# Placement of the node-degree matmuls in the TensorE stream of the first graph layer, and the waits around them

A Trainium2 kernel in raw Bass, reviewed for correctness before it was run.

## The reference

~~~python
import numpy as np
import jax
import jax.numpy as jnp
def _softmax(x, axis=-1):
    return jax.nn.softmax(x, axis=axis)
def _gelu(x):
    return jax.nn.gelu(x, approximate=True)
def _silu(x):
    return jax.nn.silu(x)
def _sigmoid(x):
    return jax.nn.sigmoid(x)
def _layernorm(x, axis=-1, eps=1e-05):
    m = jnp.mean(x, axis=axis, keepdims=True)
    v = jnp.var(x, axis=axis, keepdims=True)
    return (x - m) / jnp.sqrt(v + eps)
def _scatter_add(tgt, idx, src, axis=0):
    return tgt.at[idx].add(src)
def _segment_sum(src, seg, n):
    return jax.ops.segment_sum(src, seg, n)
kernel_name = 'mk_gnn_resnorm_d4_gnn_r32_22ccdc'
def setup_inputs(seed: int=0):
    np.random.seed(seed)
    _w = jnp.asarray
    def _rec_inputs():
        import jax
        import jax.numpy as jnp
        _gk = jax.random.key(seed)
        x = -0.0002928 + 1 * jax.random.normal(jax.random.fold_in(_gk, 1), (512, 256), jnp.float32)
        _s = jax.random.randint(jax.random.fold_in(_gk, 2), (4096,), 0, 512, jnp.int32)
        _d = jax.random.randint(jax.random.fold_in(_gk, 3), (4096,), 0, 512, jnp.int32)
        _loop = jnp.arange(512, dtype=jnp.int32)
        src = jnp.concatenate([_s, _d, _loop])
        dst = jnp.concatenate([_d, _s, _loop])
        _o = jnp.argsort(dst, stable=True)
        src = src[_o]
        dst = dst[_o]
        edge_type_8 = jax.random.randint(jax.random.fold_in(_gk, 13), (8704,), 0, 8, jnp.int32)
        edge_weight = jax.random.uniform(jax.random.fold_in(_gk, 14), (8704,), jnp.float32, 0.0, 1)
        node_type_4 = jax.random.randint(jax.random.fold_in(_gk, 15), (512,), 0, 4, jnp.int32)
        return (x, src, dst, edge_type_8, edge_weight, node_type_4)
    x, src, dst, edge_type_8, edge_weight, node_type_4 = _rec_inputs()
    def _L0_gnn_setup():
        import jax, jax.numpy as jnp
        import numpy as np
        N_NODES = 512
        N_EDGES = 8192
        D_IN = 256
        D_OUT = 256
        key = jax.random.key(seed)
        k1, k2, k3, k4 = jax.random.split(key, 4)
        x = jax.random.normal(k1, (N_NODES, D_IN), dtype=jnp.float32)
        edge_index = jax.random.randint(k2, (2, N_EDGES), 0, N_NODES, dtype=jnp.int64)
        limit = float(np.sqrt(6.0 / (D_IN + D_OUT)))
        W = jax.random.uniform(k3, (D_OUT, D_IN), minval=-limit, maxval=limit, dtype=jnp.float32)
        B = jax.random.normal(k4, (D_OUT, D_IN), dtype=jnp.float32) * 0.02
        return {'x': x, 'edge_index': edge_index, 'W': W, 'B': B}
    _L0_gnn_all = _L0_gnn_setup()
    _L0_gnn_in = {k: v for k, v in _L0_gnn_all.items() if k in ('W', 'B')}
    del _L0_gnn_all
    def _L1_gnn_setup():
        import jax, jax.numpy as jnp
        import numpy as np
        N_NODES = 50000
        N_EDGES = 25000
        F_IN = 256
        F_OUT = 64
        HEADS = 4
        LEAKY_ALPHA = 0.2
        key = jax.random.key(seed)
        ks = jax.random.split(key, 8)
        x = jax.random.normal(ks[0], (N_NODES, F_IN), dtype=jnp.float32)
        W = jax.random.normal(ks[1], (HEADS, F_IN, F_OUT), dtype=jnp.float32) * 0.05
        a_self = jax.random.normal(ks[2], (HEADS, F_OUT), dtype=jnp.float32) * 0.05
        a_neigh = jax.random.normal(ks[3], (HEADS, F_OUT), dtype=jnp.float32) * 0.05
        bias = jnp.zeros((HEADS, F_OUT), dtype=jnp.float32)
        adj_val = jnp.ones((N_EDGES,), dtype=jnp.float32)
        edge_row = jax.random.randint(ks[4], (N_EDGES,), 0, N_NODES, dtype=jnp.int32)
        edge_col = jax.random.randint(ks[5], (N_EDGES,), 0, N_NODES, dtype=jnp.int32)
        return {'x': x, 'W': W, 'a_self': a_self, 'a_neigh': a_neigh, 'bias': bias, 'adj_val': adj_val, 'edge_row': edge_row, 'edge_col': edge_col}
    _L1_gnn_all = _L1_gnn_setup()
    _L1_gnn_in = {k: v for k, v in _L1_gnn_all.items() if k in ('W', 'a_self', 'a_neigh', 'bias')}
    del _L1_gnn_all
    def _L2_gnn_setup():
        import jax, jax.numpy as jnp
        import numpy as np
        ALPHA = 0.2
        N_NODES = 3125
        N_EDGES = 50000
        NFEAT = 256
        HID = 64
        NHEADS = 4
        def _gat_head(x, src, dst, Wh, ah, n_nodes):
            hid = Wh.shape[1]
            h = x @ Wh
            h = jnp.where(jnp.isnan(h), 0.0, h)
            a1, a2 = (ah[0, :hid], ah[0, hid:])
            alpha_src = h @ a1
            alpha_dst = h @ a2
            s = alpha_src[src] + alpha_dst[dst]
            e = jnp.exp(-jax.nn.leaky_relu(s, ALPHA))
            e = jnp.where(jnp.isnan(e), 0.0, e)
            rowsum = jax.ops.segment_sum(e, src, num_segments=n_nodes)
            hp = jax.ops.segment_sum(e[:, None] * h[dst], src, num_segments=n_nodes)
            hp = jnp.where(jnp.isnan(hp), 0.0, hp)
            hp = hp / rowsum[:, None]
            hp = jnp.where(jnp.isnan(hp), 0.0, hp)
            return jax.nn.elu(hp)
        key = jax.random.key(seed)
        k1, k2, k3, k4 = jax.random.split(key, 4)
        x = jax.random.normal(k1, (N_NODES, NFEAT), dtype=jnp.float32)
        edge_index = jax.random.randint(k2, (2, N_EDGES), 0, N_NODES, dtype=jnp.int64)
        W = jax.random.normal(k3, (NHEADS, NFEAT, HID), dtype=jnp.float32) * (1.414 * np.sqrt(2.0 / (NFEAT + HID)))
        a = jax.random.normal(k4, (NHEADS, 1, 2 * HID), dtype=jnp.float32) * (1.414 * np.sqrt(2.0 / (1 + 2 * HID)))
        return {'x': x, 'edge_index': edge_index, 'W': W, 'a': a}
    _L2_gnn_all = _L2_gnn_setup()
    _L2_gnn_in = {k: v for k, v in _L2_gnn_all.items() if k in ('W', 'a')}
    del _L2_gnn_all
    def _L3_gnn_setup():
        import jax, jax.numpy as jnp
        import numpy as np
        N_NODES = 625
        N_EDGES = 10000
        IN_DIM = 256
        OUT_DIM = 256
        N_HEADS = 4
        D_K = OUT_DIM // N_HEADS
        N_NTYPES = 4
        N_RELS = 8
        SQRT_DK = float(np.sqrt(D_K))
        def _typed_matmul(x, W, node_type):
            all_t = jnp.einsum('ni,tio->tno', x, W)
            return all_t[node_type, jnp.arange(x.shape[0])]
        key = jax.random.key(seed)
        ks = jax.random.split(key, 12)
        xav = lambda k, shape, fan: jax.random.normal(k, shape, jnp.float32) * (1.0 / np.sqrt(fan))
        return {'h': jax.random.normal(ks[0], (N_NODES, IN_DIM), jnp.float32), 'k_linears': xav(ks[1], (N_NTYPES, IN_DIM, OUT_DIM), IN_DIM), 'q_linears': xav(ks[2], (N_NTYPES, IN_DIM, OUT_DIM), IN_DIM), 'v_linears': xav(ks[3], (N_NTYPES, IN_DIM, OUT_DIM), IN_DIM), 'a_linears': xav(ks[4], (N_NTYPES, OUT_DIM, OUT_DIM), OUT_DIM), 'relation_att': xav(ks[5], (N_RELS, N_HEADS, D_K, D_K), D_K), 'relation_msg': xav(ks[6], (N_RELS, N_HEADS, D_K, D_K), D_K), 'relation_pri': jnp.ones((N_RELS, N_HEADS), jnp.float32), 'skip': jnp.ones((N_NTYPES,), jnp.float32), 'node_type': jax.random.randint(ks[7], (N_NODES,), 0, N_NTYPES), 'etype': jnp.sort(jax.random.randint(ks[8], (N_EDGES,), 0, N_RELS)), 'row_idx': jax.random.randint(ks[9], (N_EDGES,), 0, N_NODES), 'col_idx': jax.random.randint(ks[10], (N_EDGES,), 0, N_NODES)}
    _L3_gnn_all = _L3_gnn_setup()
    _L3_gnn_in = {k: v for k, v in _L3_gnn_all.items() if k in ('k_linears', 'q_linears', 'v_linears', 'a_linears', 'relation_att', 'relation_msg', 'relation_pri', 'skip')}
    del _L3_gnn_all
    return {'x': x, 'src': src, 'dst': dst, 'edge_type_8': edge_type_8, 'edge_weight': edge_weight, 'node_type_4': node_type_4, 'L0_gnn_W': _L0_gnn_in['W'], 'L0_gnn_B': _L0_gnn_in['B'], 'L1_gnn_W': _L1_gnn_in['W'], 'L1_gnn_a_self': _L1_gnn_in['a_self'], 'L1_gnn_a_neigh': _L1_gnn_in['a_neigh'], 'L1_gnn_bias': _L1_gnn_in['bias'], 'L2_gnn_W': _L2_gnn_in['W'], 'L2_gnn_a': _L2_gnn_in['a'], 'L3_gnn_k_linears': _L3_gnn_in['k_linears'], 'L3_gnn_q_linears': _L3_gnn_in['q_linears'], 'L3_gnn_v_linears': _L3_gnn_in['v_linears'], 'L3_gnn_a_linears': _L3_gnn_in['a_linears'], 'L3_gnn_relation_att': _L3_gnn_in['relation_att'], 'L3_gnn_relation_msg': _L3_gnn_in['relation_msg'], 'L3_gnn_relation_pri': _L3_gnn_in['relation_pri'], 'L3_gnn_skip': _L3_gnn_in['skip']}
def reference(x, src, dst, edge_type_8, edge_weight, node_type_4, L0_gnn_W, L0_gnn_B, L1_gnn_W, L1_gnn_a_self, L1_gnn_a_neigh, L1_gnn_bias, L2_gnn_W, L2_gnn_a, L3_gnn_k_linears, L3_gnn_q_linears, L3_gnn_v_linears, L3_gnn_a_linears, L3_gnn_relation_att, L3_gnn_relation_msg, L3_gnn_relation_pri, L3_gnn_skip):
    import jax
    import jax.numpy as jnp
    def _L0_gnn_ref(x, edge_index, W, B):
        import jax, jax.numpy as jnp
        import numpy as np
        N_NODES = 512
        N_EDGES = 8192
        D_IN = 256
        D_OUT = 256
        N = x.shape[0]
        src = edge_index[0]
        dst = edge_index[1]
        A = jnp.zeros((N, N), dtype=x.dtype).at[dst, src].set(1.0)
        deg = jnp.bincount(dst, length=N).astype(x.dtype)
        inv_deg = 1.0 / jnp.where(deg == 0, 1.0, deg)
        propagated = inv_deg[:, None] * (A @ x)
        return propagated @ W.T + x @ B.T
    def _L1_gnn_ref(x, W, a_self, a_neigh, bias, adj_val, edge_row, edge_col):
        import jax, jax.numpy as jnp
        import numpy as np
        N_NODES = 50000
        N_EDGES = 25000
        F_IN = 256
        F_OUT = 64
        HEADS = 4
        LEAKY_ALPHA = 0.2
        N = x.shape[0]
        feats = jnp.einsum('nf,hfo->hno', x, W)
        s_self = jnp.einsum('hno,ho->hn', feats, a_self)
        s_neigh = jnp.einsum('hno,ho->hn', feats, a_neigh)
        z = s_self[:, edge_row] + s_neigh[:, edge_col]
        e = jnp.where(z > 0, z, LEAKY_ALPHA * z) * adj_val[None, :]
        def seg_softmax(e_h):
            m = jax.ops.segment_max(e_h, edge_row, num_segments=N)
            ex = jnp.exp(e_h - m[edge_row])
            s = jax.ops.segment_sum(ex, edge_row, num_segments=N)
            return ex / s[edge_row]
        alpha = jax.vmap(seg_softmax)(e)
        def aggregate(alpha_h, feat_h):
            return jax.ops.segment_sum(alpha_h[:, None] * feat_h[edge_col], edge_row, num_segments=N)
        out = jax.vmap(aggregate)(alpha, feats) + bias[:, None, :]
        out = jnp.transpose(out, (1, 0, 2)).reshape(N, -1)
        return jax.nn.relu(out)
    def _L2_gnn_ref(x, edge_index, W, a):
        import jax, jax.numpy as jnp
        import numpy as np
        ALPHA = 0.2
        N_NODES = 3125
        N_EDGES = 50000
        NFEAT = 256
        HID = 64
        NHEADS = 4
        def _gat_head(x, src, dst, Wh, ah, n_nodes):
            hid = Wh.shape[1]
            h = x @ Wh
            h = jnp.where(jnp.isnan(h), 0.0, h)
            a1, a2 = (ah[0, :hid], ah[0, hid:])
            alpha_src = h @ a1
            alpha_dst = h @ a2
            s = alpha_src[src] + alpha_dst[dst]
            e = jnp.exp(-jax.nn.leaky_relu(s, ALPHA))
            e = jnp.where(jnp.isnan(e), 0.0, e)
            rowsum = jax.ops.segment_sum(e, src, num_segments=n_nodes)
            hp = jax.ops.segment_sum(e[:, None] * h[dst], src, num_segments=n_nodes)
            hp = jnp.where(jnp.isnan(hp), 0.0, hp)
            hp = hp / rowsum[:, None]
            hp = jnp.where(jnp.isnan(hp), 0.0, hp)
            return jax.nn.elu(hp)
        n_nodes = x.shape[0]
        src, dst = (edge_index[0], edge_index[1])
        outs = [_gat_head(x, src, dst, W[h], a[h], n_nodes) for h in range(W.shape[0])]
        out = jnp.concatenate(outs, axis=1)
        return jax.nn.elu(out)
    def _L3_gnn_ref(h, k_linears, q_linears, v_linears, a_linears, relation_att, relation_msg, relation_pri, skip, node_type, etype, row_idx, col_idx):
        import jax, jax.numpy as jnp
        import numpy as np
        N_NODES = 625
        N_EDGES = 10000
        IN_DIM = 256
        OUT_DIM = 256
        N_HEADS = 4
        D_K = OUT_DIM // N_HEADS
        N_NTYPES = 4
        N_RELS = 8
        SQRT_DK = float(np.sqrt(D_K))
        def _typed_matmul(x, W, node_type):
            all_t = jnp.einsum('ni,tio->tno', x, W)
            return all_t[node_type, jnp.arange(x.shape[0])]
        n = h.shape[0]
        k = _typed_matmul(h, k_linears, node_type).reshape(n, N_HEADS, D_K)
        q = _typed_matmul(h, q_linears, node_type).reshape(n, N_HEADS, D_K)
        v = _typed_matmul(h, v_linears, node_type).reshape(n, N_HEADS, D_K)
        q_att = jnp.einsum('nhd,rhde->rnhe', q, relation_att)
        v_msg = jnp.einsum('nhd,rhde->rnhe', v, relation_msg)
        aw_q_edge = q_att[etype, col_idx]
        msg_edge = v_msg[etype, row_idx]
        attn_score = jnp.sum(aw_q_edge * k[row_idx], axis=-1)
        score = attn_score * (relation_pri[etype] / SQRT_DK)
        m = jax.ops.segment_max(score, col_idx, num_segments=n)
        ex = jnp.exp(score - m[col_idx])
        denom = jax.ops.segment_sum(ex, col_idx, num_segments=n)
        alpha = ex / denom[col_idx]
        agg = jax.ops.segment_sum(alpha[..., None] * msg_edge, col_idx, num_segments=n)
        agg = agg.reshape(n, OUT_DIM)
        out = _typed_matmul(agg, a_linears, node_type)
        out = jax.nn.sigmoid(skip)[node_type][:, None] * out
        return out
    edge_index = jnp.stack([src, dst])
    x = _layernorm(x + _L0_gnn_ref(x, edge_index, L0_gnn_W, L0_gnn_B), axis=-1)
    x = _layernorm(x + _L1_gnn_ref(x, L1_gnn_W, L1_gnn_a_self, L1_gnn_a_neigh, L1_gnn_bias, edge_weight, src, dst), axis=-1)
    x = _layernorm(x + _L2_gnn_ref(x, edge_index, L2_gnn_W, L2_gnn_a), axis=-1)
    x = _layernorm(x + _L3_gnn_ref(x, L3_gnn_k_linears, L3_gnn_q_linears, L3_gnn_v_linears, L3_gnn_a_linears, L3_gnn_relation_att, L3_gnn_relation_msg, L3_gnn_relation_pri, L3_gnn_skip, node_type_4, edge_type_8, src, dst), axis=-1)
    return x
_drawn_inputs = setup_inputs
def setup_inputs(seed=0):
    import zlib
    import numpy as np
    out = dict(_drawn_inputs(seed))
    spreads = {'L1_gnn_bias': (0.0, 0.1), 'L3_gnn_relation_pri': (1.0, 0.2), 'L3_gnn_skip': (1.0, 0.6)}
    factors = {'edge_weight': 3.443, 'L1_gnn_a_self': 4.403}
    for name, (base, spread) in spreads.items():
        noise = np.random.default_rng([zlib.crc32(name.encode()), seed]).standard_normal(out[name].shape)
        drawn = base * np.exp(spread * noise) if base else spread * noise
        out[name] = jnp.asarray(drawn.astype(out[name].dtype))
    for name, factor in factors.items():
        out[name] = (out[name] * factor).astype(out[name].dtype)
    return out
~~~

## The kernel before

This version passed the check below.

Parts that the change does not touch are left out, as marked.

~~~python
import concourse.bass as bass
from concourse import mybir
from contextlib import ExitStack
N = 512
E = 8704
D = 256
H = 4
DK = D // H
RELS = 8
TYPES = 4
P = 128
NB = N // P
KC = D // P
EC = E // P
TILES = EC + NB
W1 = 4 + D
W3 = 2 * D
BANK = 512
HALVES = 18
UN = 8
HALF = UN // 2
assert HALVES == TILES // HALF and EC % UN == HALF
BIG = 2.0 ** 100
EPS = 1e-5
SPREAD = (0, 1, 6, 7)
SPARE = (6, 7, 1, 2, 3, 6, 7, 1)
EARLY = 20
def gnn_kernel(nc, x_in, src_in, dst_in, etype_in, ew_in, ntype_in, w0_in, b0_in, w1_in, aself_in, aneigh_in,
# ... lines 29 to 31 left out
    ALU = mybir.AluOpType
    ACT = mybir.ActivationFunctionType
    X = mybir.AxisListType.X
    ctx = ExitStack()
    with ctx:
        def sb(name, shape, dt):
            return ctx.enter_context(nc.sbuf_tensor(name, shape, dt))
        def sem(name):
            return ctx.enter_context(nc.semaphore(name))
        slots_src = nc.dram_tensor("slots_src", (P * TILES, 4), f32, kind="Internal").ap()
        slots_dst = nc.dram_tensor("slots_dst", (P * TILES, 4), f32, kind="Internal").ap()
        table1 = nc.dram_tensor("table1", (N, W1), f32, kind="Internal").ap()
        table3 = nc.dram_tensor("table3", (RELS * N, W3), f32, kind="Internal").ap()
# ... lines 45 to 82 left out
        msgD = part(28960, 2048).rearrange("p (a r w) -> p a r w", r=RELS, a=2)
        count = part(31008, 2048).rearrange("p (b n) -> p b n", b=NB)
        w1x = part(33056, 528).rearrange("p (c w) -> p c w", c=KC)
        w2x = part(33584, 528).rearrange("p (c w) -> p c w", c=KC)
# ... lines 87 to 93 left out
        LATE = 20768 // W3
# ... lines 95 to 100 left out
        onesb = sb("onesb", [P, P], bf16)
        ones_f = sb("ones_f", [P, 72], f32)
        zerob = sb("zerob", [P, W1], bf16)
        iota16 = sb("iota16", [P, N], f16)
# ... lines 105 to 137 left out
        PS = ctx.enter_context(nc.psum_tensor("PS", [P, 8, BANK], f32))
# ... lines 139 to 159 left out
        bx_done = sem("xB_done")
        count_moved = sem("counts_moved")
        adj_ready = sem("adjacency_ready")
        ax_done = sem("adj_x_done")
# ... lines 164 to 187 left out
        wide_ready = sem("spread_scores_moved")
        wide_used = sem("spread_scores_halved")
        max_ready = sem("node_maxima_ready")
        maxe_done = sem("maxima_on_edges")
        diff_ready = sem("differences_ready")
        exp_ready = sem("exponentials_ready")
        message_ready = sem("messages_ready")
        hotf_ready = sem("hotf_ready")
        summed = sem("messages_summed")
        sums_done = sem("sums_done")
        wx_ready = sem("weight_vectors_ready")
        h_done = sem("h_done")
        spread2_done = sem("source_scores_spread")
        h_moved = sem("h_moved")
        pexp_ready = sem("pair_exp_ready")
        pmin_ready = sem("pair_minima_for_pool")
        pw_by_pool = sem("pair_weights_by_pool")
        pw_ready = sem("pair_weights_ready")
        hpT_done = sem("pair_sumsT_done")
        hpT_moved = sem("pair_sumsT_moved")
        hp_done = sem("pair_sums_done")
        elu_in = sem("elu_arguments_ready")
        elu_exp = sem("elu_exp_ready")
        xm_ready = sem("typed_x_ready")
        kv_done = sem("keys_values_done")
        kv_moved = sem("keys_values_moved")
        q_done = sem("queries_done")
        q_split = sem("queries_split")
        rel_done = sem("relation_products_done")
        rel_moved_a = sem("relation_products_moved_act")
        rel_moved_v = sem("relation_products_moved_dve")
        t3_written = [sem(f"table3_written{k}") for k in range(2)]
        skip_in_s = sem("skip_exp_ready")
        am_ready = sem("typed_sums_ready")
        o_done = sem("output_products_done")
        out_written = sem("output_written")
        block = ctx.enter_context(nc.Block())
        def turns(engine, first, end):
            with engine.Fori(first, end) as i:
                yield i
        def pair_weights_done(engine, n):
            engine.wait_ge(pw_by_pool if n % 2 else pw_ready, n // 2 + 1)
        @block.sync
        def _(sp):
            for k, a in enumerate((src_in, dst_in, etype_in)):
                sp.dma_start(edges_i[:, k, :], a.rearrange("(p j) -> p j", p=P)).then_inc(loads["edges"], 16)
            sp.dma_start(edge_w, ew_in.rearrange("(p j) -> p j", p=P)).then_inc(loads["edges"], 16)
            sp.dma_start(x[:, :, :], x_in.rearrange("(b p) f -> p b f", p=P)).then_inc(loads["x"], 16)
            sp.dma_start(w0_nat, w0_in.rearrange("(b p) i -> p b i", p=P)).then_inc(loads["w0"], 16)
            sp.dma_start(b0_nat, b0_in.rearrange("(b p) i -> p b i", p=P)).then_inc(loads["w0"], 16)
            for c in range(KC):
                sp.dma_start(w1x[:, c, 4:4 + D].rearrange("p (h o) -> p h o", h=H),
                             w1_in[:, c * P:(c + 1) * P, :].rearrange("h p o -> p h o")).then_inc(loads["w1"], 16)
                sp.dma_start(w2x[:, c, 0:D].rearrange("p (h o) -> p h o", h=H),
                             w2_in[:, c * P:(c + 1) * P, :].rearrange("h p o -> p h o")).then_inc(loads["w2"], 16)
            sp.dma_start(abc[:, 0, :], aneigh_in.rearrange("(o h) f -> o (h f)", o=1).broadcast_to([P, D])).then_inc(loads["w1"], 16)
            sp.dma_start(abc[:, 1, :], aself_in.rearrange("(o h) f -> o (h f)", o=1).broadcast_to([P, D])).then_inc(loads["w1"], 16)
            sp.dma_start(abc[:, 2:4, :], a2_in.rearrange("h o f -> o (h f)").broadcast_to([P, 2 * D])).then_inc(loads["w2"], 16)
            sp.dma_start(bias1[:, :], bias1_in.rearrange("(o h) f -> o (h f)", o=1).broadcast_to([P, D])).then_inc(loads["w1"], 16)
            sp.wait_ge(pool_step, 7)
            for h in range(H):
                a, s = h // 2, (h % 2) * DK
                sp.dma_start(att_nat[s:s + DK, :, a, s:s + DK], att_in[:, h, :, :].rearrange("r d e -> d r e")).then_inc(loads["rel"], 16)
                sp.dma_start(msgD[s:s + DK, a, :, s:s + DK], msg_in[:, h, :, :].rearrange("r d e -> d r e")).then_inc(loads["rel"], 16)
            sp.dma_start(pri_bc, pri_in.rearrange("(o r) h -> o (r h)", o=1).broadcast_to([P, RELS * H])).then_inc(loads["rel"], 16)
            sp.dma_start(alin[:, :, :, :], alin_in.rearrange("t (c p) o -> p t c o", p=P)).then_inc(loads["alin"], 16)
            sp.dma_start(type_row, ntype_in.rearrange("(o n) -> o n", o=1).broadcast_to([P, N])).then_inc(loads["types"], 16)
            with nc.allow_non_contiguous_dma(reason="512 types, once"):
                sp.dma_start(types_i, ntype_in.rearrange("(b p) -> p b", p=P)).then_inc(loads["types"], 16)
            sp.dma_start(skip_e[:, 0, :], skip_in.rearrange("(o n) -> o n", o=1).broadcast_to([P, TYPES])).then_inc(loads["types"], 16)
            for g, table in ((0, slots_src), (1, slots_dst)):
                if g == 1:
                    for b in range(NB):
                        sp.wait_ge(feat_moved, b + 1)
                        sp.dma_start(table1[b * P:(b + 1) * P, :], feat1[:, b, 0:W1]).then_inc(table1_written[b], 16)
                for u in range(4):
                    sp.wait_ge(scattered[g][u], 16 * (EC // 4))
                sp.dma_start(slots[g][:, :, :], table.rearrange("(p t) w -> p t w", p=P)).then_inc(slots_loaded[g], 16)
            sp.wait_ge(hotf_ready, HALVES)
            for k, a in enumerate((klin_in, qlin_in, vlin_in)):
                sp.dma_start(kqv[:, k, :, :, :], a.rearrange("t (c p) o -> p t c o", p=P)).then_inc(loads["kqv"], 16)
            t3 = table3.rearrange("(r b p) w -> p b r w", p=P, b=NB)
            for b in range(NB):
                sp.wait_ge(rel_moved_a, 4 * (b + 1))
                sp.wait_ge(rel_moved_v, 4 * (b + 1))
                sp.dma_start(t3[:, b, :, :], stage[:, b % 2, :, :]).then_inc(t3_written[b % 2], 16)
            sp.wait_ge(x_ready, 4 * NB)
            sp.dma_start(out.rearrange("(b p) f -> p b f", p=P), x[:, :, :]).then_inc(out_written, 16)
            sp.wait_ge(out_written, 16)
        @block.gpsimd
        def _(pool):
            pool.memset(identf[:, :], 0.0).then_inc(pool_step, 1)
            pool.memset(empty[:, :, :], 0.0).then_inc(pool_step, 1)
            pool.memset(before[:, :], 0.0).then_inc(pool_step, 1)
            pool.wait_ge(pool_step, 3)
            pool.memset(empty[:, :, 0], -1.0).then_inc(pool_step, 1)
            pool.affine_select(out=identf[:, :], in_=identf[:, :], compare_op=ALU.not_equal, fill=1.0, base=0,
                               pattern=[[-1, P]], channel_multiplier=1).then_inc(pool_step, 1)
            pool.affine_select(out=before[:, :], in_=before[:, :], compare_op=ALU.is_ge, fill=1.0, base=0,
                               pattern=[[-1, P]], channel_multiplier=1).then_inc(fixed, 1)
            pool.memset(onesb[:, :], 1.0).then_inc(fixed, 1)
            pool.memset(minus_one_f, -1.0).then_inc(fixed, 1)
            pool.memset(small[:, 104:105].bitcast(bf16), -1.0).then_inc(fixed, 1)
            pool.memset(ones_f[:, :], 1.0).then_inc(fixed, 1)
            pool.memset(zerob[:, :], 0.0).then_inc(fixed, 1)
            pool.iota(iota16[:, :], pattern=[[1, N]], base=0, channel_multiplier=0,
                      allow_small_or_imprecise_dtypes=True).then_inc(fixed, 1)
            pool.iota(tile_at[:, :], pattern=[[P, TILES]], base=0, channel_multiplier=0,
                      allow_small_or_imprecise_dtypes=True).then_inc(fixed, 1)
            pool.wait_ge(pool_step, 5)
            pool.tensor_copy(identb[:, :], identf[:, :]).then_inc(fixed, 1)
            pool.tensor_scalar(bigI[:, :], identf[:, :], BIG, None, ALU.mult).then_inc(fixed, 1)
            for table in (slots_src, slots_dst):
                pool.dma_start(table.rearrange("(p t) w -> p t w", p=P), empty[:, :, :]).then_inc(prefilled, 16)
            for nat in (att_nat, msgD):
                pool.memset(nat, 0.0).then_inc(pool_step, 1)
            def scatter(g, table, j):
                if j >= 4:
                    pool.wait_ge(scattered[g][j % 4], 16 * (j // 4))
                pool.indirect_dma_start(out=table, out_offset=bass.IndirectOffsetOnAxis(ap=address[g][:, j:j + 1], axis=0),
                                        in_=payload[g][:, j, :], in_offset=None).then_inc(scattered[g][j % 4], 16)
            def gather(g, table, rows, t):
                if t >= 4:
                    pool.wait_ge(gathered[g][t % 4], 16 * (t // 4))
                pool.indirect_dma_start(out=rows[:, t, :], out_offset=None, in_=table,
                                        in_offset=bass.IndirectOffsetOnAxis(ap=slots[g][:, t, 1:2].bitcast(u32), axis=0))\
                    .then_inc(gathered[g][t % 4], 16)
            pool.wait_ge(prefilled, 32)
            pool.wait_ge(address_ready, 1)
            for j in range(EC):
                scatter(0, slots_src, j)
            pool.wait_ge(address_ready, 2)
            for j in range(EARLY):
                scatter(1, slots_dst, j)
            pool.wait_ge(slots_loaded[0], 16)
            for b in range(NB):
                pool.wait_ge(table1_written[b], 16)
            for t in range(TILES):
                gather(0, table1, rows1, t)
            for j in range(EARLY, EC):
                scatter(1, slots_dst, j)
            for n in range(1, NB * H, 2):
                pool.wait_ge(pmin_ready, n // 2 + 1)
                pool.tensor_tensor(pair_w[:, n // H, n % H, :], exp_ring[:, n % 4, 0, :], countT[:, n // H, :], ALU.mult).then_inc(pw_by_pool, 1)
            pool.wait_ge(slots_loaded[1], 16)
            pool.wait_ge(t3_written[0], 32)
            pool.wait_ge(t3_written[1], 32)
            for t in range(TILES):
                if t == LATE:
                    pool.wait_ge(q_split, 2)
                gather(1, table3, rows3, t)
            def target_hotf(i, first):
                for half in range(2):
                    if not first:
                        pool.wait_ge(summed, i * UN + (half * HALF + HALF - UN + TILES))
                    for u in range(half * HALF, half * HALF + 2):
                        ins = pool.tensor_scalar(hotf[:, u, :], iota16[:, 0:P], slots[1][:, i * UN + u, 0:1], None, ALU.is_equal)
                    ins.then_inc(hotf_ready, 1)
            pool.wait_ge(max_ready, 2)
            target_hotf(0, True)
            for i in range(1, TILES // UN):
                target_hotf(i, False)
        @block.tensor
        def _(pe):
            def blocks_of(g, t0):
                return nc.values_load_multi_w_load_instructions(
                    block_of[g][0:1, bass.ds(t0, HALF)], engines=(mybir.EngineType.PE,), min_val=0, max_val=NB - 1,
                    skip_runtime_bounds_check_because="a sum of three comparisons, each 0 or 1")[1]
            def transposes(source, banks, done, waits=()):
                for c in range(KC):
                    for b in range(NB):
                        last = nc.tensor.transpose(PS[:, banks[c], b * P:(b + 1) * P], source[:, b, c * P:(c + 1) * P], identf[:, :])
                    last.then_inc(done, 1)
            def group_prefix(bank):
                nc.tensor.matmul(PS[:, bank, 0:4], before[:, :], small[:, 0:2].bitcast(bf16), start=True, stop=True)
                nc.tensor.matmul(PS[:, bank, 4:8], onesb[:, :], small[:, 0:2].bitcast(bf16), start=True, stop=True).then_inc(prefix_done, 1)
            pe.wait_ge(fixed, 10)
            pe.wait_ge(totals_ready, 1)
            group_prefix(4)
            def count_turn(i, first, n=UN):
                for u in range(n):
                    pe.wait_ge(hots_ready, i * UN + (u + 1))
                    for b in range(NB):
                        ins = nc.tensor.matmul(PS[:, b, :], hot_ring[:, u, 0, b * P:(b + 1) * P], hot_ring[:, u, 1, :],
                                               start=(first and u == 0), stop=(n < UN and u == n - 1), skip_group_check=True)
                    ins.then_inc(hots_used, 1)
            count_turn(0, True)
            for i in turns(pe, 1, EC // UN):
                count_turn(i, False)
            count_turn(EC // UN, False, EC % UN)
            pe.wait_ge(loads["x"], 16)
            transposes(x, (5, 6), prep_done)
            pe.wait_ge(loads["w0"], 32)
            for nat, bank in ((w0_nat, 7), (b0_nat, 4)):
                if bank == 4:
                    pe.wait_ge(address_ready, 1)
                for c in range(KC):
                    for b in range(KC):
                        last = nc.tensor.transpose(PS[:, bank, c * D + b * P:c * D + (b + 1) * P], nat[:, b, c * P:(c + 1) * P], identf[:, :])
                last.then_inc(prep_done, 1)
            pe.wait_ge(count_moved, NB)
            for d in range(NB):
                for b in range(NB):
                    nc.tensor.matmul(PS[:, 2, d:d + 1], count[:, b, d * P:(d + 1) * P], ones_f[:, 0:1], start=(b == 0), stop=(b == NB - 1))
            pe.wait_ge(totals_ready, 2)
            group_prefix(3)
            pe.wait_ge(prep_moved, 4)
            for b in range(NB):
                for c in range(KC):
                    last = nc.tensor.matmul(PS[:, 6 + b // 2, (b % 2) * D:(b % 2 + 1) * D], xT[:, c, b * P:(b + 1) * P], b0T[:, c, :],
                                            start=(c == 0), stop=(c == KC - 1))
            last.then_inc(bx_done, 1)
            pe.wait_ge(adj_ready, NB)
            for c in range(KC):
                for b in range(NB):
                    last = nc.tensor.matmul(PS[:, 4 + c, :], x[:, b, c * P:(c + 1) * P], adj[:, b, :], start=(b == 0), stop=(b == NB - 1))
                last.then_inc(ax_done, 1)
            pe.wait_ge(ax_moved, 2)
            for b in range(NB):
                for c in range(KC):
                    last = nc.tensor.matmul(PS[:, b // 2, (b % 2) * D:(b % 2 + 1) * D], axT[:, c, b * P:(b + 1) * P], w0T[:, c, :],
                                            start=(c == 0), stop=(c == KC - 1))
                if b % 2:
                    last.then_inc(l0_done, 1)
            def source_masks():
                for i in range(TILES // UN):
                    pe.wait_ge(hot_src_ready, i + 1)
                    if i >= 2:
                        pe.wait_ge(hotT_src_moved, i - 1)
                    for u in range(UN):
                        last = nc.tensor.transpose(PS[:, 6 + i % 2, :].bitcast(bf16)[:, u * P:(u + 1) * P], hot_src[:, i * UN + u, :], identb[:, :])
                    last.then_inc(hotT_src_done, 1)
            def mask_group(q, first=False):
                for half in range(2):
                    pe.wait_ge(hotm1_ready, q + half + 1)
                    if not first:
                        pe.wait_ge(hotT_moved, q + (half - 1))
                    for u in range(HALF):
                        last = nc.tensor.transpose(PS[:, half, :].bitcast(bf16)[:, u * P:(u + 1) * P], hotm1[:, half * HALF + u, :], identb[:, :])
                    last.then_inc(hotT_done, 1)
            pe.wait_ge(x_ready, NB)
            transposes(x, (4, 5), xT_done)
            pe.wait_ge(xT_moved, 2)
            pe.wait_ge(wx_ready, 4 * KC)
            for b in range(NB):
                for c in range(KC):
                    last = nc.tensor.matmul(PS[:, b, 0:264], xT[:, c, b * P:(b + 1) * P], w1x[:, c, :], start=(c == 0), stop=(c == KC - 1))
                last.then_inc(feat_done, 1)
            source_masks()
            pe.wait_ge(feat_moved, NB)
            def for_later_layers():
                pe.wait_ge(loads["rel"], 16 * 9)
                for n in range(4):
                    for k in range(4):
                        last = nc.tensor.transpose(PS[:, SPARE[n], k * P:(k + 1) * P], att_nat[:, (n % 2) * 4 + k, n // 2, :], identf[:, :])
                    last.then_inc(att_done, 1)
                for d in range(NB):
                    if d >= 1:
                        pe.wait_ge(att_moved, 8 * d)
                    for b in range(NB):
                        last = nc.tensor.transpose(PS[:, SPARE[4 + d], b * P:(b + 1) * P], count[:, b, d * P:(d + 1) * P], identf[:, :])
                    last.then_inc(cT_done, 1)
            def edge_layer(g):
                bi = g * TILES // UN
                def near(s):
                    half = s % 2
                    if g == 1:
                        block = blocks_of(g, s * HALF)
                        if s >= 2:
                            pe.wait_ge(near_used, HALVES + 2 * (s - 1))
                    elif s >= 2:
                        pe.wait_ge(near_used, s - 1)
                    for u in range(HALF):
                        t = s * HALF + u
                        if g == 0:
                            dst = PS[:, 2 + half, u * H:(u + 1) * H]
                        else:
                            dst = PS[:, 2 + half * 2 + u // 2, (u % 2) * D:(u % 2 + 1) * D]
                        for k in range(3):
                            rhs = self3[:, k, t, :] if g == 0 else parts3[:, k, bass.ds(block[u], 1), :].rearrange("p o w -> p (o w)")
                            last = nc.tensor.matmul(dst, hotT[:, t, :], rhs, start=(k == 0), stop=(k == 2), skip_group_check=True)
                        if u == HALF - 1 or (g == 1 and u % 2):
                            last.then_inc(near_done, 1)
                def spread(s):
                    pe.wait_ge(score_ready, g * HALVES + s + 1)
                    for u in range(HALF):
                        if s > 0 and u % 2 == 0:
                            pe.wait_ge(wide_ready, 2 * (g * HALVES + s - 1) + u // 2 + 1)
                        t, r = s * HALF + u, (s % 2) * HALF + u
                        bank = PS[:, SPREAD[u], :].rearrange("p (h e) -> p h e", h=H)
                        if g == 0:
                            nc.tensor.matmul(bank, hot_src[:, t, :], bigI[:, :].unsqueeze(1).broadcast_to([P, H, P]), start=True, stop=False,
                                             skip_group_check=True)
                        else:
                            nc.tensor.matmul(bank, bigI[:, :], hotT[:, t, :].unsqueeze(1).broadcast_to([P, H, P]), start=True, stop=False,
                                             skip_group_check=True)
                            nc.tensor.matmul(PS[:, SPREAD[u], :], bigI[:, :], minus_one.broadcast_to([P, BANK]), start=False, stop=False,
                                             skip_group_check=True)
                        for h in range(H):
                            last = nc.tensor.matmul(bank[:, h, :], score_b[:, r, h:h + 1].broadcast_to([P, P]), identb[:, :],
                                                    start=False, stop=(h == H - 1), skip_group_check=True)
                        if u % 2:
                            last.then_inc(spread_done, 1)
                if g == 0:
                    pe.wait_ge(hotT_src_moved, TILES // UN)
                else:
                    pe.wait_ge(hotT_moved, HALVES)
                near(0)
                for s in range(HALVES):
                    if s + 1 < HALVES:
                        near(s + 1)
                    spread(s)
                if g == 0:
                    pe.wait_ge(wide_ready, 2 * HALVES)
                    for_later_layers()
                pe.wait_ge(max_ready, g + 1)
                for t in range(TILES):
                    last = nc.tensor.matmul(PS[:, 0, t * H:(t + 1) * H], hotT[:, t, :], tile_max[:, t, :], start=True, stop=True,
                                            skip_group_check=True)
                last.then_inc(maxe_done, 1)
                if g == 0:
                    pe.wait_ge(cT_moved, NB)
                for b in range(NB):
                    nc.tensor.matmul(PS[:, 4 + b, 0:W1], onesb[:, :], zerob[:, :], start=True, stop=False, skip_group_check=True)
                def sums_turn(i):
                    for u in range(UN):
                        if u % HALF == 0:
                            block = blocks_of(g, i * UN + u)
                            pe.wait_ge(message_ready, (i + bi) * 2 + (u // HALF + 1))
                            pe.wait_ge(hotf_ready, (i + bi) * 2 + (u // HALF + 1))
                        src = rows1[:, bass.ds(i * UN + u, 1), :] if g == 0 else rows3[:, bass.ds(i * UN + u, 1), D - 4:W3]
                        nc.tensor.matmul(sums[:, bass.ds(block[u % HALF] * BANK, W1)], hotf[:, u, :], src.rearrange("p o w -> p (o w)"),
                                         start=False, stop=False, skip_group_check=True).then_inc(summed, 1)
                for i in turns(pe, 0, TILES // UN):
                    sums_turn(i)
                for b in range(NB):
                    last = nc.tensor.matmul(PS[:, 4 + b, 0:W1], onesb[:, :], zerob[:, :], start=False, stop=True, skip_group_check=True)
                last.then_inc(sums_done, 1)
            pe.wait_ge(self_split, 1)
            edge_layer(0)
            pe.wait_ge(x_ready, 2 * NB)
            transposes(x, (0, 1), xT_done)
            pe.wait_ge(xT_moved, 4)
            for h in range(H):
                for c in range(KC):
                    last = nc.tensor.matmul(PS[:, h, :], w2x[:, c, 260 + h:261 + h].broadcast_to([P, P]), xT[:, c, :],
                                            start=(c == 0), stop=(c == KC - 1))
                last.then_inc(spread2_done, 1)
                b = h
                for c in range(KC):
                    last = nc.tensor.matmul(PS[:, 4 + b, 0:260], xT[:, c, b * P:(b + 1) * P], w2x[:, c, 0:260], start=(c == 0), stop=(c == KC - 1))
                last.then_inc(h_done, 1)
            pe.wait_ge(h_moved, NB)
            for b in range(NB):
                for h in range(H):
                    pair_weights_done(pe, b * H + h)
                    last = nc.tensor.matmul(PS[0:DK + 1, 4 + h, :], hx[:, b, h, :], pair_w[:, b, h, :], start=(b == 0), stop=(b == NB - 1))
                    if b == NB - 1:
                        last.then_inc(hpT_done, 1)
            for h in range(H):
                pe.wait_ge(hpT_moved, h + 1)
                for s in range(NB):
                    last = nc.tensor.transpose(PS[:, s, h * 65:(h + 1) * 65], hpT[0:DK + 1, h, s * P:(s + 1) * P], identf[0:DK + 1, 0:DK + 1])
            last.then_inc(hp_done, 1)
            pe.wait_ge(x_ready, 3 * NB)
            transposes(x, (0, 1), xT_done)
            pe.wait_ge(loads["kqv"], 48)
            group = 0
            for k, bank in ((0, 4), (2, 2)):
                for o in range(KC):
                    for t in range(TYPES):
                        pe.wait_ge(xm_ready, t + 1)
                        for c in range(KC):
                            last = nc.tensor.matmul(PS[:, bank + o, :], kqv[:, k, t, c, o * P:(o + 1) * P], xmT[:, t, c, :],
                                                    start=(t == 0 and c == 0), stop=(t == TYPES - 1 and c == KC - 1))
                        if t == TYPES - 1:
                            last.then_inc(kv_done, 1)
                        if t % 2 and group < HALVES // 2:
                            if group == 0:
                                pe.wait_ge(xT_moved, 6)
                            mask_group(2 * group, group == 0)
                            group += 1
            mask_group(2 * group)
            pe.wait_ge(kv_moved, 4)
            pe.wait_ge(hotT_moved, HALVES)
            n = 0
            for b in range(NB):
                for a in range(2):
                    for r in range(0, RELS, 4):
                        if n >= 2:
                            pe.wait_ge(rel_moved_a, n - 1)
                        nc.tensor.matmul(PS[:, n % 2, :], kT[:, a, b * P:(b + 1) * P], attT[:, a, r:r + 4, :].rearrange("p r w -> p (r w)"),
                                         start=True, stop=True).then_inc(rel_done, 1)
                        if n >= 2:
                            pe.wait_ge(rel_moved_v, n - 1)
                        nc.tensor.matmul(PS[:, 4 + n % 2, :], vT[:, a, b * P:(b + 1) * P], msgD[:, a, r:r + 4, :].rearrange("p r w -> p (r w)"),
                                         start=True, stop=True).then_inc(rel_done, 1)
                        n += 1
            for b in range(NB):
                for t in range(TYPES):
                    for c in range(KC):
                        last = nc.tensor.matmul(PS[:, 6 + b // 2, (b % 2) * D:(b % 2 + 1) * D], xmT[:, t, c, b * P:(b + 1) * P], kqv[:, 1, t, c, :],
                                                start=(t == 0 and c == 0), stop=(t == TYPES - 1 and c == KC - 1))
                if b % 2:
                    last.then_inc(q_done, 1)
            pe.wait_ge(q_split, 2)
            pe.wait_ge(rel_moved_a, 16)
            pe.wait_ge(rel_moved_v, 16)
            edge_layer(1)
            pe.wait_ge(am_ready, 1)
            transposes(agg, (0, 1), xT_done)
            pe.wait_ge(loads["alin"], 16)
            pe.wait_ge(xT_moved, 8)
            for b in range(NB):
                for t in range(TYPES):
                    for c in range(KC):
                        last = nc.tensor.matmul(PS[:, 2 * b + t // 2, (t % 2) * D:(t % 2 + 1) * D], aggT[:, c, b * P:(b + 1) * P], alin[:, t, c, :],
                                                start=(c == 0), stop=(c == KC - 1))
# ... lines 606 to 608 left out
        def _(act):
# ... lines 610 to 612 left out
            for b in range(NB):
                copy(count[:, b, :], PS[:, b, :], count_moved)
            for n, (dst, bank) in enumerate(((xT[:, 0, :], 5), (xT[:, 1, :], 6), (w0T.rearrange("p c o -> p (c o)"), 7),
                                             (b0T.rearrange("p c o -> p (c o)"), 4))):
# ... lines 617 to 722 left out
        def _(dve):
# ... lines 724 to 729 left out
            def grouping(g, half, bank):
                key = edges_i[:, g, :]
                T = group_tmp
# ... lines 733 to 767 left out
            def group_totals(g, key, ind, scan, loc_i, blk_i):
# ... lines 769 to 780 left out
                for k in range(NB):
                    ins = v.tensor_tensor_scan(scan[:, k, :], ones_f[:, 0:EC], ind[:, k, :], 0.0, ALU.mult, ALU.add)
                then(ins)
                v.tensor_copy(small[:, 0:2].bitcast(bf16), scan[:, :, EC - 1]).then_inc(totals_ready, 1)
# ... lines 785 to 806 left out
            for b in range(NB):
                dve.wait_ge(count_moved, b + 1)
                v.tensor_scalar(adj[:, b, :], count[:, b, :], 1.0, None, ALU.min).then_inc(adj_ready, 1)
            mv = small[:, 40:48].rearrange("p (b k) -> p b k", k=2)
            stats = small[:, 8:32].rearrange("p (b k) -> p b k", k=6)
# ... lines 812 to 1118 left out
_INS = ['x', 'src', 'dst', 'edge_type_8', 'edge_weight', 'node_type_4', 'L0_gnn_W', 'L0_gnn_B', 'L1_gnn_W', 'L1_gnn_a_self',
        'L1_gnn_a_neigh', 'L1_gnn_bias', 'L2_gnn_W', 'L2_gnn_a', 'L3_gnn_k_linears', 'L3_gnn_q_linears', 'L3_gnn_v_linears',
        'L3_gnn_a_linears', 'L3_gnn_relation_att', 'L3_gnn_relation_msg', 'L3_gnn_relation_pri', 'L3_gnn_skip']
def kernel(**inputs):
# ... lines 1123 to 1128 left out
    for name in _INS:
        a = _np.ascontiguousarray(inputs[name])
        arrays[f"in_{name}_dram"] = a
        args.append(nc.dram_tensor(f"in_{name}_dram", a.shape, _mybir.dt.from_np(a.dtype), kind="ExternalInput").ap())
    args.append(nc.dram_tensor("out_0_dram", (N, D), _mybir.dt.float32, kind="ExternalOutput").ap())
# ... lines 1134 to 1137 left out
~~~

## The change

The sixteen small fp32 matmuls that turn the edge-count matrix into node degrees leave the stretch before the second group prefix. They now run after the adjacency products, where TensorE would otherwise idle until `ax_moved`. The second prefix and the `x @ B.T` products can therefore start sooner. The separate `count_moved` wait goes away because `adj_ready` already follows every count copy.

~~~diff
--- before.py
+++ after.py
@@ -384,12 +384,8 @@
                 for c in range(KC):
                     for b in range(KC):
                         last = nc.tensor.transpose(PS[:, bank, c * D + b * P:c * D + (b + 1) * P], nat[:, b, c * P:(c + 1) * P], identf[:, :])
                 last.then_inc(prep_done, 1)
-            pe.wait_ge(count_moved, NB)
-            for d in range(NB):
-                for b in range(NB):
-                    nc.tensor.matmul(PS[:, 2, d:d + 1], count[:, b, d * P:(d + 1) * P], ones_f[:, 0:1], start=(b == 0), stop=(b == NB - 1))
             pe.wait_ge(totals_ready, 2)
             group_prefix(3)
             pe.wait_ge(prep_moved, 4)
             for b in range(NB):
@@ -401,8 +397,11 @@
             for c in range(KC):
                 for b in range(NB):
                     last = nc.tensor.matmul(PS[:, 4 + c, :], x[:, b, c * P:(c + 1) * P], adj[:, b, :], start=(b == 0), stop=(b == NB - 1))
                 last.then_inc(ax_done, 1)
+            for d in range(NB):
+                for b in range(NB):
+                    nc.tensor.matmul(PS[:, 2, d:d + 1], count[:, b, d * P:(d + 1) * P], ones_f[:, 0:1], start=(b == 0), stop=(b == NB - 1))
             pe.wait_ge(ax_moved, 2)
             for b in range(NB):
                 for c in range(KC):
                     last = nc.tensor.matmul(PS[:, b // 2, (b % 2) * D:(b % 2 + 1) * D], axT[:, c, b * P:(b + 1) * P], w0T[:, c, :],
~~~

## The check

The check is the build for the chip, then a run in the instruction-level simulator with its race detector on. The run must end, and the outputs must be finite and agree with the reference within bounds. The ways it can end:

A. it passes
B. a data race: two accesses to the same memory (SBUF, PSUM or DRAM) that nothing orders, a PSUM bank conflict among them
C. a semaphore race: a wait that different increments can meet, or an increment or clear that is not ordered with a wait and can change what the wait sees
D. deadlock or hang: instructions wait on each other for ever, whether the build finds the cycle, the simulator stops, or the run times out
E. NaN or inf turns up in an output or on the way
F. wrong values: finite, but they differ from the reference by more than the check allows
G. a read of memory that was never written or still holds another tile's data, or an access out of bounds
H. the build refuses the kernel: no space, an operand or instruction that the hardware rules do not allow, or a check of the builder such as low-precision accumulation
I. the chip stops the program with an error

## The review, before the run

**Moved matmuls, inputs.** They read `count`, which ScalarE writes with `copy(count[:, b, :], PS[:, b, :], count_moved)`. VectorE waits `count_moved, b + 1` before each `adj_ready` increment. TensorE waits `adj_ready, NB` before the adjacency products. All four copies therefore precede the moved reads transitively, and the dropped wait costs nothing here. `ones_f` is covered by `fixed, 10`. Safe.

**Moved matmuls, bank 2.** ScalarE's read of count bank 2 is ordered by the same chain. The adjacency products use banks 4 and 5, `bx` uses 6 and 7, and layer 0 uses 0 and 1. The next use of bank 2 is the feature matmuls after `x_ready, NB`. Start and stop flags are unchanged per column. Safe on the write side.

**Bank 3, which the diff does not edit.** Count matmuls leave their sums in banks 0 to 3, and ScalarE copies all four out. `group_prefix(3)` then writes `PS[:, 3, 0:4]` and `PS[:, 3, 4:8]` with `start=True`. The old stream had `pe.wait_ge(count_moved, NB)` ahead of it, so that wait also protected bank 3. Now only `pe.wait_ge(totals_ready, 2)` stands before it.

The other TensorE waits since the count turns are `loads["x"]`, `loads["w0"]` and `address_ready, 1`. None of them visibly follows a ScalarE copy. `prep_moved, 4` would probably help, since ScalarE's preparation copies follow the count copies, but it comes after `group_prefix(3)`.

The question is whether the second `totals_ready` increment implies `count_moved` = 4. It comes from VectorE after scans over edge keys, which need no counts. VectorE's visible `count_moved` waits stand in the adjacency loop. TensorE's order of prefix, `bx`, then adjacency suggests that the second totals precede that loop. VectorE needs ring space (`hots_used`) to finish the one-hots. `hots_used` shows that the matmul ended, not that ScalarE read the bank.

In that order nothing separates TensorE's bank 3 write from ScalarE's read of `PS[:, 3, :]`. Columns 0 to 7 overlap exactly, in all four quadrants. The Trainium skill's PSUM page says such an access pair must be guarded by bank and quadrant, because the hardware does not arbitrate. Besides the conflict, eight count columns could take prefix values. The sixteen intervening transposes only take time; they establish no order.

**Degree readers.** The moved matmuls carry no increment. Formerly the `prefix_done` increment in `group_prefix(3)` followed them, as did `bx_done` and `ax_done`. Now the first later increment is `l0_done`. A VectorE reader that waits on `prefix_done`, `bx_done` or `ax_done` would race with bank 2. One that waits on `l0_done` is safe. The reader is among the lines left out and is unchanged, so this is a second exposure.

**Counts and deadlock.** No increment is added or removed: `prefix_done` still reaches 2, `ax_done` 2 and `l0_done` 2. TensorE waits for less than before, so no new cycle appears. No wait gains another source of increments.

**Shapes and numerics.** Operands, dtypes and accumulation order are identical. The build sees the same instructions in another order. Bank 2 still holds old counts until the degrees land, so an early degree reader would get wrong finite data rather than unwritten bytes.

**Least trust.** `pe.wait_ge(totals_ready, 2)` directly followed by `group_prefix(3)`. It is safe only if VectorE raises the second total after it has seen all four count copies. The hidden part of VectorE's stream could do that, but the visible part points the other way.

Chances: A 19%, B 74%, C 1%, D 1%, E 1%, F 3%, G 1%, H 0%, I 0%.

Forecast: B.

## The result

The version failed with a data race.

~~~text
PsumBankConflict: PSUM bank conflict (core 0): Activation READ(PS) and the earlier PE WRITE(PS) both use PSUM bank 3, partitions 0-31, and nothing orders them: the earlier instruction is PE instruction #292 and engine Activation is only synchronized with PE instructions through #274. Two engines may not access one 2048-byte PSUM bank within the same 32-partition quadrant at the same time, reads included and whether or not their bytes overlap (here partitions 0-127 on PE and 0-127 on Activation): the bank is one single-ported RAM per partition and the hardware does not arbitrate. On trn2 the NEFF runs to completion and NRT reports TRAINIUM_NC_ERROR_TYPE_PSUM_COLLISION (NRT_EXEC_COMPLETED_WITH_ERR, code 1004), a colliding read can return corrupted data and a colliding Activation or DVE write is mostly dropped; measured for every pairing of a PE write, an Activation read or write and a DVE read or write in one block, clean across quadrants and across banks. Order the two with a semaphore wait, or put them on different banks. (neuron-cc's scheduler fences such pairs, in a pass concourse does not run; Tile serializes the accesses to each PSUM bank.)
Prior Instruction I-1482 :  PE Matmult out=[dt.float32@PS_set+1540:[[4096, 128], [1, 4]]] in=[dt.bfloat16@small_set:[[256, 128], [1, 4]], dt.bfloat16@onesb_set:[[128, 128], [1, 128]]] start_tensor_calc=True stop_tensor_calc=True tile_size=(128, 128) tile_position=(0, 0)  update:S[group_prefix_done]++1
Current Instruction I-5421 : ACT Activation out=[dt.float32@region_set+32544:[[36864, 128], [1, 512]]] in=[dt.float32@PS_set+1536:[[4096, 128], [1, 512]], 0, 1, 0] func=ActivationFunctionType.Copy  update:S[counts_moved]++1
~~~

## The repair

A later version passed the same check. Against the failing version:

~~~diff
--- before.py
+++ after.py
@@ -379,18 +379,19 @@
             transposes(x, (5, 6), prep_done)
             pe.wait_ge(loads["w0"], 32)
             for nat, bank in ((w0_nat, 7), (b0_nat, 4)):
                 if bank == 4:
                     pe.wait_ge(address_ready, 1)
                 for c in range(KC):
                     for b in range(KC):
                         last = nc.tensor.transpose(PS[:, bank, c * D + b * P:c * D + (b + 1) * P], nat[:, b, c * P:(c + 1) * P], identf[:, :])
                 last.then_inc(prep_done, 1)
+            pe.wait_ge(count_moved, NB)
             pe.wait_ge(totals_ready, 2)
             group_prefix(3)
             pe.wait_ge(prep_moved, 4)
             for b in range(NB):
                 for c in range(KC):
                     last = nc.tensor.matmul(PS[:, 6 + b // 2, (b % 2) * D:(b % 2 + 1) * D], xT[:, c, b * P:(b + 1) * P], b0T[:, c, :],
                                             start=(c == 0), stop=(c == KC - 1))
             last.then_inc(bx_done, 1)
             pe.wait_ge(adj_ready, NB)
~~~

## Why

**The fault.** The diff moved the degree matmuls and dropped the wait in front of them, `pe.wait_ge(count_moved, NB)`. That wait had a second job. It also stood ahead of `group_prefix(3)`, which writes `PS[:, 3, 0:4]` and `PS[:, 3, 4:8]`. Bank 3 is one of the four banks that hold the edge counts until ScalarE moves them out with `copy(count[:, b, :], PS[:, b, :], count_moved)`.

After the change only `pe.wait_ge(totals_ready, 2)` stands directly before the prefix. The waits between the count turns and that point are `loads["x"]`, `loads["w0"]` and `address_ready, 1`. The detector's finding shows that none of these orders TensorE after the last count copy.

**The message, worked out.** The prior instruction writes four columns at `PS_set+1540`. Bank 3 starts at 3 × 512 = 1536, so this is `PS[:, 3, 4:8]`. That is the second matmul of `group_prefix(3)`, which carries the `prefix_done` increment.

The current instruction reads 512 columns at `PS_set+1536` and writes `region_set+32544`. `count` begins at 31008, and 31008 + 3 × 512 = 32544. It is therefore the copy with `b` equal to 3.

The instruction numbers fit as well, if matmuls and transposes alone are counted:

- The first prefix is 2.
- The count turns are 68 × 4 = 272, which ends at #274.
- The transposes that follow are 8 for `x`, 4 for `w0_nat` and 4 for `b0_nat`, which ends at #290.
- The second prefix is #291 and #292.

So "only synchronized with PE instructions through #274" says that ScalarE knew the last count matmul had finished, and nothing later. TensorE went on through 16 transposes and wrote bank 3. The copy of bank 3 then met that write with no order between them. The tool calls the PE write the earlier one, so the simulator reached the prefix before this copy.

**The repair.** It puts `pe.wait_ge(count_moved, NB)` back, now directly before `pe.wait_ge(totals_ready, 2)`. Each of the four copies increments `count_moved` once, so the value 4 means all four banks have been read. The prefix write to bank 3 then follows the read that it collided with. This is a real ordering and cures the fault. It does not merely quiet the check.

That one line is the whole repair. The degree matmuls stay after the adjacency products. Their new place is therefore not the cause, and the later version passed with it.

**What stays open.** ScalarE's own wait lines and VectorE's order around the second `totals_ready` are among the lines left out. That ScalarE waits on `hots_used` before the copies is only inferred from #274. The run stopped at the conflict, so it does not show whether the counts, and with them the output, would have come out wrong.

## On a chip

Harm is possible on a chip: the skill's PSUM page says the hardware does not arbitrate such an access pair, raises `PSUM_COLLISION` (status 1004) and mostly gives the reader wrong data. Even without an overlap in time, the code would let the prefix overwrite columns 0 to 7 of bank 3 before the copy reads them. Whether the timing on a chip brings either about was not run.

## The review in hindsight

The forecast was right, and so was the place. The deciding step was to look past the moved matmuls at a line the diff does not edit: "so that wait also protected bank 3". The review then listed the remaining TensorE waits and noted that `hots_used` "shows that the matmul ended, not that ScalarE read the bank". The tool's #274 bears out that distinction, since by count it is the last count matmul.

It was also right that the dropped wait cost nothing for the moved matmuls' inputs, because `adj_ready` follows the copies. That follows from the code; the repaired version's pass does not test it alone, since there the `count_moved` wait stands ahead of those matmuls again.

The second exposure it raised, a degree reader waiting on an earlier increment, was not confirmed: the later version passed with the degree matmuls in their new place. The review had marked that reader as not visible, so this was a fair reservation rather than an error.

## What to carry to other kernels

When a wait is removed because the instructions behind it moved, check every later instruction in that engine's stream up to the next wait that implies the same thing. One wait may guard the reuse of a bank by code that the change does not touch. A semaphore on a matmul's completion says the bank is filled; it does not say that a reader has finished. For that, look for an increment that the reader raises after its read, or one ordered after that. Count PSUM ownership by bank and quadrant: here eight columns written into a bank of 512 were enough to conflict.
